# A change to a kernel

A Trainium2 kernel in raw Bass. Each change is traced through the code before it is run; then its result is given, and at the end why.

## The inputs

From the reference program:

~~~python
kernel_name = 'mk_adaln_d1_jaxref_r4_48d38d'
~~~

The reference program's inputs, by name, type and shape:

~~~text
L0_attn_x: float32 [4, 1024, 256]
L0_attn_w_qkv: float32 [768, 256]
L0_attn_b_qkv: float32 [768]
L0_attn_w_o: float32 [256, 256]
L0_attn_b_o: float32 [256]
L0_ffn_gate_weight: float32 [32, 256]
L0_ffn_e_score_correction_bias: float32 [32]
L0_ffn_experts_gate_up: float32 [32, 256, 256]
L0_ffn_experts_down: float32 [32, 256, 128]
L0_ffn_shared_gate_w: float32 [256, 256]
L0_ffn_shared_up_w: float32 [256, 256]
L0_ffn_shared_down_w: float32 [256, 256]
L0_c: float32 [4, 256]
L0_wmod: float32 [256, 1536]
~~~

## The kernel

This version passes the check below. Parts that the changes do not touch are left out, as marked.

~~~python
from contextlib import ExitStack
import concourse.bass as bass
from concourse import mybir
from concourse.alu_op_type import AluOpType as ALU
ACT = mybir.ActivationFunctionType
F32 = mybir.dt.float32
BF16 = mybir.dt.bfloat16
I32 = mybir.dt.int32
AX = mybir.AxisListType
P = 128
B, S, D = 4, 1024, 256
H, HD = 16, 16
T = B * S
KC = D // P
CH = 512
TPC = CH // P
CPB = S // CH
LN_EPS = 1e-5
# ... lines 19 to 27 stand in the diff
EPG = E // GROUPS
INTER = 128
SHARED = 256
# ... lines 31 to 34 left out
CAP = T + P
LIST_ROWS = E * CAP + E * P
TARGET = D + E
ROW = D + 2 * E
# ... lines 39 to 45 left out
    def __init__(self, eng, sem, base=0):
        self.eng, self.sem, self.count, self.links = eng, sem, base, 0
    def link(self, instruction):
        instruction.then_inc(self.sem, 1)
        self.count = self.count + 1
        self.links += 1
        self.eng.wait_ge(self.sem, self.count)
# ... lines 53 to 58 left out
        self.count = start + (end - first) * links
# ... lines 60 to 75 left out
def projection_phase(nc, env):
    NCH = B * CPB
    QKT = 2 * KC
    NARROW = 2 * D
    WIDE = 4 * D
    with ExitStack() as ctx:
        def sb(name, shape, dt):
            return ctx.enter_context(nc.sbuf_tensor(name, shape, dt))
        xin = sb("xin", [P, 2, TPC, D], F32)
# ... lines 85 to 95 left out
        parts = sb("parts", [P, QKT, 3, CH], BF16)
# ... lines 97 to 104 left out
        psT = ctx.enter_context(nc.psum_tensor("psT", [P, KC, CH], F32))
        psQK = ctx.enter_context(nc.psum_tensor("psQK", [P, QKT, CH], F32))
        psV = ctx.enter_context(nc.psum_tensor("psV", [P, 2, 2, D], F32))
# ... lines 108 to 172 left out
        def _(dve):
            LN_LINKS = 8
            def norm(c, b, u):
                chain = Chain(dve, ch, LN_LINKS * c)
                dve.wait_ge(x_in[u], 16 * (b + 1))
                for i in range(TPC):
                    ins = nc.vector.bn_stats(stats[:, u, i], xin[:, u, i])
# ... lines 180 to 215 left out
            def values(c, b, u):
                if isinstance(c, int) and c == 0:
                    dve.wait_ge(bv_in, 16)
                for n in range(2):
                    dve.wait_ge(v_done, 2 * c + n + 1)
                    if n == 0:
                        wait(dve, v_stored[u], 16 * NG * b)
                    nc.vector.tensor_tensor(
                        vst[:, u, 2 * n:2 * n + 2, :, 0:HD], psV[:, n].rearrange("p i (h d) -> p i h d", h=H),
                        env.bv_bc[:].rearrange("p (h d) -> p h d", h=H).unsqueeze(1).to_broadcast([P, 2, H, HD]),
                        ALU.add).then_inc(v_ok, 1)
# ... lines 227 to 288 left out
        def _(pe):
            def turn(c, u):
                pe.wait_ge(normed, c + 1)
                wait(pe, modulated, KC * c)
                for k in range(KC):
                    for i in range(TPC):
                        mm = nc.tensor.transpose(psT[:, k, i * P:(i + 1) * P], xhat[:, u, i, k * P:(k + 1) * P],
                                                 env.ident[:])
                    mm.then_inc(turned, 1)
            def queries_keys(c, u):
                pe.wait_ge(modulated, KC * (c + 1))
                for j in range(QKT):
# ... lines 301 to 303 left out
                    for k in range(KC):
                        mm = nc.tensor.matmul(psQK[:, j], env.wqkv[:, j // KC, k, (j % KC) * P:(j % KC) * P + P],
                                              hT[:, u, k], start=(k == 0), stop=(k == KC - 1))
                    mm.then_inc(qk_done, 1)
            def modulation():
                pe.wait_ge(silu, 1)
                pe.wait_ge(wmod_c_in, 16)
                for n in range(2):
                    for m in range(KC):
                        for k in range(KC):
                            at = (n * KC + m) * B
                            last = nc.tensor.matmul(psQK[:, 0, at:at + B],
# ... lines 316 to 319 left out
                for n in range(2):
                    for k in range(KC):
                        last = nc.tensor.matmul(psV[0:B, n].rearrange("b i d -> b (i d)"), scT[:, k],
# ... lines 323 to 325 left out
            def values(c, u):
                if isinstance(c, int) and c == 0:
                    pe.wait_ge(rows_ok, 1)
                for n in range(2):
                    wait(pe, v_ok, 2 * (c - 1) + n + 1)
                    for i in range(2):
                        for k in range(KC):
                            mm = nc.tensor.matmul(psV[:, n, i], hT[:, u, k, (2 * n + i) * P:(2 * n + i + 1) * P],
                                                  env.wqkv[:, 2, k, :], start=(k == 0), stop=(k == KC - 1))
                    mm.then_inc(v_done, 1)
# ... lines 336 to 346 left out
def attention_phase(nc, env):
    QH = S // 512
    STEPS = QH * KT
# ... lines 350 to 362 stand in the diff
        den = sb("den", [HG * HD, S // HD], F32)
        inverse = sb("inverse", [HG * HD, S // HD], F32)
        spare_to = sb("spare_to", [P, E, E], I32)
        piece_max = sb("piece_max", [P, HG * KT, 2], F32)
        row_max = sb("row_max", [P, HG * KT], F32)
        neg_max = sb("neg_max", [P, HG * KT], BF16)
        neg_max_t = sb("neg_max_t", [P, HG * KT], BF16)
        psE = ctx.enter_context(nc.psum_tensor("psE", [P, 2, 2, 512], F32))
        psM = ctx.enter_context(nc.psum_tensor("psM", [P, RING, 512], F32))
        psO = ctx.enter_context(nc.psum_tensor("psO", [P, 512], F32))
        (ones_ok, scored, exp_ok, summed, piece_done, piece_read, max_ready, max_stored, max_there, o_read,
         o_stored, den_in, inverted, inv_stored, ch) = (
            env.sem("att_" + n) for n in ("ones_ok", "scored", "exp_ok", "summed", "piece_done", "piece_read",
                                          "max_ready", "max_stored", "max_there", "o_read", "o_stored", "den_in", "inverted", "inv_stored",
                                          "chain"))
        loaded = [env.sem(f"att_loaded{g}") for g in range(NG)]
        pads_built, spare_in, const_in = (env.sem("att_" + n) for n in ("pads_built", "spare_in", "const_in"))
        def over_batches(eng, body):
            body(0, False)
# ... lines 382 to 399 stand in the diff
                sp.wait_ge(max_ready, group + 1)
# ... lines 401 to 408 stand in the diff
                    at = 2 * HD * j
                    sp.dma_start(env.o_d[bass.ds(b, 1), g * HG + j].rearrange("o r d a -> (o d) r a"),
                                 o_sb[at:at + HD]).then_inc(o_stored, 16)
                    sp.dma_start(env.den_d[bass.ds(b, 1), g, j], o_sb[at + HD:at + HD + 1]).then_inc(o_stored, 16)
            def load_sums(b, g):
                sp.wait_ge(o_stored, 16 * 2 * HG * (b * NG + g + 1))
                sp.dma_start(den[:], env.den_d[bass.ds(b, 1), g].rearrange("o j r a -> (o j r) a")).then_inc(den_in, 16)
# ... lines 416 to 419 left out
            def body(b, last):
                for g in range(NG):
                    first = isinstance(b, int) and b == 0 and g == 0
                    before = (b, g - 1) if g else (b - 1, NG - 1)
                    if not first:
                        load_sums(*before)
                        store_inverse(*before)
                    if not (last and g == NG - 1):
                        put_max(b * NG + g + 1, (g + 1) % NG)
                    if not last:
# ... lines 430 to 435 stand in the diff
            for to, of in ((env.wo, env.woT), (env.gate_w, env.gateT), (env.wsg, env.wsgT), (env.wsd, env.wsdT)):
                sp.dma_start(to[:], of.rearrange("(k p) n -> p k n", p=P)).then_inc(const_in, 16)
            sp.dma_start(env.bo_bc[:], env.bo_d.to_broadcast([P, D])).then_inc(const_in, 16)
            sp.dma_start(env.ebias[:], env.ebias_d.to_broadcast([P, E])).then_inc(const_in, 16)
# ... lines 440 to 451 left out
        def _(pool):
# ... lines 453 to 455 left out
            nc.gpsimd.iota(spare_to[:], [[P, E], [0, E]], base=T * TOPK + E * P, channel_multiplier=1
                           ).then_inc(pads_built, 1)
        @block.vector
        def _(dve):
# ... lines 460 to 466 stand in the diff
                dve.wait_ge(piece_read, PIECES * (group + 1))
                chain.link(nc.vector.tensor_tensor(row_max[:], piece_max[:, :, 0], piece_max[:, :, 1], ALU.max))
                chain.link(nc.vector.tensor_scalar(neg_max[:], row_max[:], -1.0, None, ALU.mult))
                wait(dve, max_stored, 4 * 16 * group)
                nc.vector.transpose(neg_max_t[:], neg_max[:]).then_inc(max_ready, 1)
            def invert(group):
                dve.wait_ge(den_in, 16 * (group + 1))
                wait(dve, inv_stored, 16 * group)
                nc.vector.reciprocal(inverse[:], den[:]).then_inc(inverted, 1)
            def body(b, last):
                for g in range(NG):
                    group = b * NG + g
                    more = not (last and g == NG - 1)
                    for n in range(PIECES):
                        if more:
                            piece_maximum(group + 1, n)
                        if n == PIECES * 3 // 4 and not (isinstance(group, int) and group == 0):
                            invert(group - 1)
# ... lines 485 to 491 stand in the diff
            over_batches(dve, body)
            invert(NGR - 1)
        @block.scalar
        def _(act):
            def copy_out(b, g, qh):
                act.wait_ge(summed, STEPS * (b * NG + g) + KT * (qh + 1))
                if qh == 0:
                    wait(act, o_stored, 16 * 2 * HG * (b * NG + g))
# ... lines 500 to 517 left out
            copy_out(B - 1, NG - 1, 1)
        @block.tensor
        def _(pe):
# ... lines 521 to 537 stand in the diff
                pe.wait_ge(exp_ok, 2 * (STEPS * group + s) + 2)
# ... lines 539 to 551 stand in the diff
                        share = (s + AHEAD) % STEPS
                        pieces = [] if last and to >= NG else list(pieces_of(share))
                        if pieces and share == 0:
                            pe.wait_ge(loaded[to % NG], 16 * LOADS * (b + 1 + to // NG))
# ... lines 556 to 559 left out
                        for n in pieces[1:2]:
                            piece(b * NG + to, to % NG, n)
                        if s:
                            weighted_values(group, g, s - 1)
                        elif not (isinstance(b, int) and b == 0 and g == 0):
# ... lines 565 to 571 stand in the diff
            pe.wait_ge(loaded[1], 16 * LOADS)
            for share in range(AHEAD):
                for n in pieces_of(share):
# ... lines 575 to 577 left out
def scatter_chunk(nc, env, u):
    for i in range(TPC):
        for j in range(TOPK):
            nc.gpsimd.indirect_dma_start(
                env.lists[:, :], bass.IndirectOffsetOnAxis(ap=env.slot6[:, u, i, j:j + 1], axis=0),
                env.rows[:, u, i, :], None).then_inc(env.scattered[u], 16)
# ... lines 584 to 589 stand in the diff
        def ps(name, shape, dt=F32):
            return ctx.enter_context(nc.psum_tensor(name, shape, dt))
# ... lines 592 to 597 stand in the diff
        stats = sb("stats2", [P, TPC, 6])
        mean, diff, var, std, rstd, newton, wsum, wrec, tok6 = (sb(n, [P, TPC]) for n in (
# ... lines 600 to 614 stand in the diff
        past = sb("past", [P, 2, WORD, E])
        past_n = sb("past_n", [P, 2, E])
        tile_no, tile_e, tile_w = (sb(n, [P, 2, WORD]) for n in ("tile_no", "tile_e", "tile_w"))
# ... lines 618 to 621 left out
        psX = ps("psX", [P, TPC, D])
        psT = ps("psT2", [P, KC, CH])
        psGP = ps("psGP", [P, 3 * TPC * E])
        psGU = ps("psGU", [P, 3, CH])
# ... lines 626 to 636 stand in the diff
        x_d = env.x.rearrange("(c i p) d -> c p i d", i=TPC, p=P)
        LOADS = 2 * KC + 1
# ... lines 639 to 644 left out
        def none_before(c):
            return isinstance(c, int) and c == 0
        @block.sync
        def _(sp):
# ... lines 649 to 659 left out
            def body(b, last):
                for u in range(CPB):
                    c = b * CPB + u
                    load(c, b, u)
                    part = bass.ds(c * (E // NCH), E // NCH)
# ... lines 665 to 670 left out
        @block.gpsimd
        def _(pool):
# ... lines 673 to 681 stand in the diff
                g.memset(shift_w[:, k:k + 1], float(1 << (EBITS * k))).then_inc(consts, 1)
# ... lines 683 to 703 stand in the diff
            a = nc.scalar
            def front(c, b, u):
# ... lines 706 to 729 left out
                    copy_rows(c, b, u)
            over_batches(act, body)
# ... lines 732 to 738 stand in the diff
                return ap.to_broadcast([P, *shape])
            def scale_out(b):
                wait(dve, projected, CPB * b)
                ga = env.modb[:, bass.ds(b, 1), 0, :]
                v.tensor_tensor(wo_g[:], wo[:], bc(ga, KC, D), ALU.mult)
                v.tensor_tensor(bo_g[:].unsqueeze(1), bo_bc[:].unsqueeze(1), ga, ALU.mult).then_inc(wo_ok, 1)
                dve.wait_ge(wo_ok, b + 1)
            def scale_shared(b):
                v.tensor_tensor(wsd_g[:], wsd[:], bc(env.modb[:, bass.ds(b, 1), 3, :], KC, D),
                                ALU.mult).then_inc(wsd_ok, 1)
# ... lines 749 to 756 stand in the diff
                v.tensor_copy(mean[:, 0:1], bo_bc[:, 0:1])
                for i in range(TPC):
                    ins_ = v.bn_stats(stats[:, i], tile(i))
                link(ins_)
# ... lines 761 to 763 left out
                for i in range(TPC):
                    ins_ = v.tensor_scalar(xhat[:, i], tile(i), mean[:, i:i + 1], rstd[:, i:i + 1], ALU.subtract,
                                           ALU.mult)
                link(ins_)
                link(v.tensor_tensor(xhat[:], xhat[:], bc(env.modb[:, bass.ds(b, 1), 2, :], TPC, D), ALU.mult))
                wait(dve, turned, KC * (c - 1))
                wait(dve, rows_ok, c - 1)
# ... lines 771 to 804 stand in the diff
                link(v.tensor_tensor(chosen[:], sc[:, u], sel[:], ALU.mult))
                link(v.tensor_reduce(wsum[:], chosen[:], AX.X, ALU.add))
                link(v.tensor_scalar(wsum[:], wsum[:], 1e-20, None, ALU.add))
                link(v.reciprocal(wrec[:], wsum[:]))
                wait(dve, scattered[u], 16 * TPC * TOPK * b)
                v.scalar_tensor_tensor(out=rows[:, u, :, D:TARGET], in0=chosen[:], scalar=ROUTED_SCALE,
                                       in1=bc(wrec[:].unsqueeze(2), TPC, E), op0=ALU.mult, op1=ALU.mult)
# ... lines 812 to 827 stand in the diff
                    dve.wait_ge(silu_ok, SC * c + m + 1)
                    dve.wait_ge(gu_done, 2 * (SC * c + m) + 2)
                    if m == 0:
                        wait(dve, y_done, c)
                    v.tensor_tensor(act_s[:, m], psGU[:, BANK["u", m]], silu[:, m], ALU.mult).then_inc(a_ok, 1)
            def add_shared(c):
# ... lines 834 to 842 stand in the diff
                    c = b * CPB + u
                    if u == 0:
                        scale_out(b)
                    front(c, b, u)
                    if not none_before(c):
                        add_shared(c - 1)
                        route(c - 1, b - 1 + u, (u + 1) % 2)
# ... lines 850 to 863 stand in the diff
            link(v.tensor_tensor(past[:], bc(need_cum[:].unsqueeze(1).unsqueeze(1), 2, WORD, E),
                                 bc(tile_no[:].unsqueeze(3), 2, WORD, E), ALU.is_le))
            v.tensor_reduce(tile_e[:], past[:], AX.X, ALU.add)
            link(v.tensor_tensor(past_n[:], past[:, :, WORD - 1], bc(need_f[:].unsqueeze(1), 2, E), ALU.mult))
# ... lines 868 to 874 left out
            with nc.allow_low_precision(reason="whole numbers below 2 ** 20"):
                v.tensor_reduce(table[:, :, 1], tile_w[:], AX.X, ALU.add).then_inc(table_ok, 1)
        @block.tensor
        def _(pe):
            t_ = nc.tensor
# ... lines 880 to 890 stand in the diff
                wait(pe, h2T_ok, KC * c)
                for k in range(KC):
                    for i in range(TPC):
                        mm = t_.transpose(psT[:, k, i * P:(i + 1) * P], h2[:, u, i, k * P:(k + 1) * P], env.ident[:])
                    mm.then_inc(turned, 1)
            def gate(c, u):
                pe.wait_ge(h2T_ok, KC * (c + 1))
                wait(pe, sc_ok, c)
                for i in range(TPC):
                    for k in range(KC):
                        mm = t_.matmul(logits[:, i * E:(i + 1) * E], h2T[:, u, k, i * P:(i + 1) * P], gate_w[:, k],
                                       start=(k == 0), stop=(k == KC - 1))
                mm.then_inc(gated, 1)
            def shared_in(c, u):
                for m in range(SC):
                    for n, what in enumerate(("g", "u")):
# ... lines 907 to 910 left out
                        for k in range(KC):
                            mm = t_.matmul(psGU[:, BANK[what, m]],
# ... lines 913 to 915 left out
            def shared_out(c, b):
# ... lines 917 to 922 left out
                for i in range(TPC):
                    for m in range(SC):
                        mm = t_.matmul(psX[:, i], act_s[:, m, i * P:(i + 1) * P], wsd_g[:, m], start=(m == 0),
                                       stop=(m == SC - 1))
                mm.then_inc(y_done, 1)
            def place(c):
# ... lines 929 to 936 stand in the diff
                    project(c, b, u)
                    if not none_before(c):
# ... lines 939 to 947 left out
def expert_phase(nc, env, block):
    DEEP = 8
    STEPS = TILES + 3
    with ExitStack() as ctx:
        def sb(name, shape, dt=F32):
            return ctx.enter_context(nc.sbuf_tensor(name, shape, dt))
# ... lines 954 to 956 left out
        rows = sb("ex_rows", [P, DEEP, ROW])
# ... lines 958 to 960 left out
        pair = sb("ex_pair", [P, DEEP, 2], I32)
        mark = env.lists_mark
        psX, psGU, psA, psY = (ctx.enter_context(nc.psum_tensor(n, [P, 2, 512], F32)) for n in (
# ... lines 964 to 969 left out
        env.landed = scattered
# ... lines 971 to 981 left out
        def exists(t):
            return not isinstance(t, int) or 0 <= t < TILES
        def experts(eng):
            words = {}
            def expert(t, u, back):
                k, n = divmod(u - back + WORD - 1, WORD)
                if isinstance(t, int):
                    key = (t - u) // DEEP, k
                else:
                    key = "round", k
                if key not in words:
                    words[key] = eng.value_load(place[0:1, bass.ds(t - u + WORD * k, 1), 1], min_val=0,
                                                max_val=(1 << EBITS * WORD) - 1)
                return (words[key] >> (EBITS * n)) & (E - 1)
            return expert
        @block.sync
        def _(sp):
# ... lines 999 to 1005 left out
            def body(t, u):
                if exists(t):
                    row = sp.value_load(place[0:1, bass.ds(t, 1), 0], min_val=0, max_val=LIST_ROWS - P)
                    wait(sp, x_done, t - DEEP + 1)
                    wait(sp, dest_ok, t - DEEP + 1)
                    sp.dma_start(rows[:, u], env.lists[bass.ds(row, P)]).then_inc(rows_in[u], 16)
            over_steps(sp, body)
        @block.tensor
# ... lines 1014 to 1019 stand in the diff
                    for k in range(KC):
                        mm = nc.tensor.transpose(psX[:, u % 2, k * P:(k + 1) * P], rows[:, u, k * P:(k + 1) * P],
                                                 env.ident[:])
                    mm.then_inc(x_done, 1)
                if exists(t - 1):
# ... lines 1025 to 1027 left out
                    wait(pe, act_ok, t - 2)
                    for k in range(KC):
                        mm = nc.tensor.matmul(psGU[:, n, 0:2 * INTER], xT[:, n, k * P:(k + 1) * P],
# ... lines 1031 to 1036 stand in the diff
                    nc.tensor.transpose(psA[:, u % 2, 0:P], act_e[:, u % 2], env.ident[:]).then_inc(a_done, 1)
                if exists(t - 3):
                    n = (u + 1) % 2
                    e = expert(t, u, 3)
                    pe.wait_ge(a_ok, t - 2)
# ... lines 1042 to 1068 left out
        def _(dve):
            expert = experts(dve)
# ... lines 1071 to 1113 left out
def combine_phase(nc, env, block):
    WIDE = 2
    NCH = T // P // WIDE
    BUFS = 4
    with ExitStack() as ctx:
        def sb(name, shape, dt=F32):
            return ctx.enter_context(nc.sbuf_tensor(name, shape, dt))
        six = sb("six", [P, BUFS, WIDE, TOPK, D])
        result = sb("result", [P, BUFS, WIDE, D])
        added, ch = (env.sem("co_" + n) for n in ("added", "chain"))
# ... lines 1124 to 1143 left out
        def _(dve):
            chain = Chain(dve, ch)
# ... lines 1146 to 1158 left out
def declare(nc, env, ctx):
    def sb(name, shape, dt):
        return ctx.enter_context(nc.sbuf_tensor(name, shape, dt))
    def dram(name, shape, dt):
        return nc.dram_tensor(name, shape, dt).ap()
    env.sem = lambda name: ctx.enter_context(nc.semaphore(name))
    env.ident = sb("ident", [P, P], F32)
    env.modc = sb("modc", [P, 2, KC, B], F32)
    env.modb = sb("modb", [P, B, 4, D], F32)
    env.mod_d = dram("modulation", (B, 4 * D), F32)
    env.qk_parts = dram("qk_parts", (2, 3, B, KC, P, S), BF16)
    env.v_d = dram("v_values", (B, NG, P, KT, HG * 2 * HD), F32)
    env.max_d = dram("maxima", (HG * KT, P // 32, 32), BF16)
    env.o_d = dram("o_sums", (B, H, HD, HD, S // HD), F32)
    env.inv_d = dram("inverse_sums", (B, H, HD, HD, S // HD), F32)
    env.den_d = dram("sums", (B, NG, HG, HD, S // HD), F32)
    env.lists = dram("lists", (LIST_ROWS, ROW), F32)
    env.table_d = dram("tile_table", (2 * P, 2), I32)
    env.results = dram("results", (RES_ROWS, D), F32)
def declare_projection(nc, env, ctx):
    env.wqkv = ctx.enter_context(nc.sbuf_tensor("wqkv", [P, 3, KC, D], F32))
    env.bqk = ctx.enter_context(nc.sbuf_tensor("bqk", [P, 2, KC], F32))
    env.bv_bc = ctx.enter_context(nc.sbuf_tensor("bv_bc", [P, D], F32))
def declare_routing(nc, env, ctx):
    for_sb = {"wo": [P, KC, D], "wsd": [P, KC, D], "bo_bc": [P, D], "gate_w": [P, KC, E], "ebias": [P, E],
              "wsg": [P, KC, 2 * SHARED], "pad_row": [P, ROW]}
    env.wo, env.wsd, env.bo_bc, env.gate_w, env.ebias, env.wsg, env.pad_row = (
        ctx.enter_context(nc.sbuf_tensor(name, shape, F32)) for name, shape in for_sb.items())
def declare_experts(nc, env, ctx):
    env.x2 = ctx.enter_context(nc.sbuf_tensor("x2", [P, T // P, D], F32))
    env.rows = ctx.enter_context(nc.sbuf_tensor("rows", [P, 2, TPC, ROW], F32))
    env.slot6 = ctx.enter_context(nc.sbuf_tensor("slot6", [P, 2, TPC, TOPK], I32))
    env.pad_slot = ctx.enter_context(nc.sbuf_tensor("pad_slot", [P, E], I32))
    env.scattered = [env.sem(f"scattered{u}") for u in range(CPB)]
    env.gu_w = ctx.enter_context(nc.sbuf_tensor("gu_w", [P, E, KC, 2 * INTER], F32))
    env.lists_mark = ctx.enter_context(nc.sbuf_tensor("lists_mark", [P, 2], F32))
    env.gu_in, env.pads_known, env.table_out = (env.sem(n) for n in ("gu_in", "pads_known", "table_out"))
# ... lines 1196 to 1237 left out
    env = Env()
    env.x, env.cT, env.wmod, env.wqkvT = aps["x"], aps["cT"], aps["wmod"], aps["wqkvT"]
    env.bqk_d, env.bv_d, env.woT, env.bo_d = aps["bqk_d"], aps["bv_d"], aps["woT"], aps["bo_d"]
    env.gateT, env.ebias_d, env.wsgT, env.wsdT = aps["gateT"], aps["ebias_d"], aps["wsgT"], aps["wsdT"]
    env.guT, env.downT = aps["guT"], aps["downT"]
    env.out = nc.dram_tensor("out_0_dram", (T, D), F32, kind="ExternalOutput").ap()
# ... lines 1244 to 1247 left out
~~~

## The check

Each version is built for the chip and then run in the instruction-level simulator with its race detector on. The run must end, and the outputs must be finite and agree with the reference within bounds. A version can fail by a data race, a semaphore race, a deadlock, NaN or inf, wrong values, a read of memory that it has not written, or a refusal by the build. The simulator fills memory that was never written with NaN and refuses most reads of bytes that still belong to an earlier tile.

## Change 1, to the kernel above

~~~diff
--- before.py
+++ after.py
@@ -19,9 +19,11 @@
 HG = 4
 NG = H // HG
 KT = S // P
-QROWS = 6 * HD
-Q_PART = (0, 0, 0, 1, 1, 2)
-K_PART = (0, 1, 2, 0, 1, 0)
+HALF = P // 2
+TERMS = 3
+QROWS = TERMS * HD
+Q_PART = ((0, 0, 1), (0, 1, 2))
+K_PART = ((0, 1, 0), (2, 1, 0))
 HI, MID, LO = range(3)
 E, TOPK = 32, 6
 GROUPS, TOPG = 8, 4
@@ -350,13 +352,14 @@
     PIECES = HG * (S // P) * 2
     RING = 3
     AHEAD = 3
-    LOADS = 13
+    LOADS = 2 * 2 * 2 * TERMS + 1
+    PAIRS = HG // 2
     NGR = B * NG
     with ExitStack() as ctx:
         def sb(name, shape, dt):
             return ctx.enter_context(nc.sbuf_tensor(name, shape, dt))
-        qa = [sb(f"q_rows{g}", [QROWS + 1, HG, S], BF16) for g in range(NG)]
-        ka = [sb(f"k_rows{g}", [QROWS + 1, HG, S], BF16) for g in range(NG)]
+        qa, qb, ka, kb = ([sb(f"{n}{g}", [P, PAIRS, S], BF16) for g in range(NG)]
+                          for n in ("q_main", "q_rest", "k_main", "k_rest"))
         va = [sb(f"v_cols{g}", [P, KT, HG * 2 * HD], F32) for g in range(NG)]
         probs = sb("probs", [P, 2, HG, 512], F32)
         o_sb = sb("o_sb", [P, HD, S // HD], F32)
@@ -382,18 +385,27 @@
             with eng.Fori(1, B - 1) as b:
                 body(b, False)
             body(B - 1, True)
+        def piece_at(n):
+            n, x = divmod(n, 2)
+            n, kh = divmod(n, 2)
+            h, qt = divmod(n, KT)
+            return x, h, qt, kh
         def pieces_of(n):
             return range(PIECES * n // STEPS, PIECES * (n + 1) // STEPS)
         block = ctx.enter_context(nc.Block())
         @block.sync
         def _(sp):
             def load(b, g):
-                for r in range(6):
-                    for n, (rows, part) in enumerate(((qa, Q_PART[r]), (ka, K_PART[r]))):
-                        sp.dma_start(
-                            rows[g][HD * r:HD * (r + 1)],
-                            env.qk_parts[n, part, bass.ds(b, 1), g // 2, (g % 2) * HG * HD:(g % 2 + 1) * HG * HD, :]
-                            .rearrange("o (h d) t -> (o d) h t", d=HD)).then_inc(loaded[g], 16)
+                for r in range(TERMS):
+                    for n, (rows, parts) in enumerate((((qa, qb), Q_PART), ((ka, kb), K_PART))):
+                        for x in range(2):
+                            for to, part in zip(rows, parts):
+                                at = HALF * x + HD * r
+                                of = ((g % 2) * HG + x * PAIRS) * HD
+                                sp.dma_start(
+                                    to[g][at:at + HD],
+                                    env.qk_parts[n, part[r], bass.ds(b, 1), g // 2, of:of + PAIRS * HD, :]
+                                    .rearrange("o (h d) t -> (o d) h t", d=HD)).then_inc(loaded[g], 16)
                 sp.dma_start(va[g][:], env.v_d[bass.ds(b, 1), g].rearrange("o p k n -> (o p) k n")
                              ).then_inc(loaded[g], 16)
             def put_max(group, g):
@@ -401,8 +413,11 @@
                 for n in range(P // 32):
                     sp.dma_start(env.max_d[:, n], neg_max_t[32 * n:32 * n + 32, :]).then_inc(max_stored, 16)
                 sp.wait_ge(max_stored, 4 * 16 * (group + 1))
-                sp.dma_start(qa[g][QROWS:QROWS + 1].rearrange("o h t -> o (h t)"),
-                             env.max_d.rearrange("h n r -> (h n r)").unsqueeze(0)).then_inc(max_there, 16)
+                for x in range(2):
+                    at = HALF * x + QROWS
+                    sp.dma_start(qa[g][at:at + 1].rearrange("o h t -> o (h t)"),
+                                 env.max_d[x * PAIRS * KT:(x + 1) * PAIRS * KT].rearrange("h n r -> (h n r)").unsqueeze(0)
+                                 ).then_inc(max_there, 16)
             def store(b, g):
                 sp.wait_ge(o_read, QH * (b * NG + g + 1))
                 for j in range(HG):
@@ -430,6 +445,7 @@
                         sp.wait_ge(summed, STEPS * (b * NG + g + 1))
                         load(b + 1, g)
                     store(b, g)
+            sp.wait_ge(ones_ok, 2 * NG)
             for g in range(NG):
                 load(0, g)
             put_max(0, 0)
@@ -460,7 +476,8 @@
             LINKS = 2
             def piece_maximum(group, n):
                 dve.wait_ge(piece_done, PIECES * group + n + 1)
-                nc.vector.tensor_reduce(piece_max[:].rearrange("p m k -> p (m k)")[:, n:n + 1], psM[:, n % RING], AX.X,
+                x, h, qt, kh = piece_at(n)
+                nc.vector.tensor_reduce(piece_max[:, (x * PAIRS + h) * KT + qt, kh:kh + 1], psM[:, n % RING], AX.X,
                                         ALU.max).then_inc(piece_read, 1)
             def finish(group):
                 chain = Chain(dve, ch, LINKS * group)
@@ -485,7 +502,9 @@
                     if more:
                         finish(group + 1)
             for g in range(NG):
-                nc.vector.memset(ka[g][QROWS:QROWS + 1], 1.0).then_inc(ones_ok, 1)
+                for x in range(2):
+                    at = HALF * x + HALF // 2
+                    nc.vector.memset(ka[g][at:at + HALF // 2], 1.0).then_inc(ones_ok, 1)
             for n in range(PIECES):
                 piece_maximum(0, n)
             finish(0)
@@ -521,17 +540,20 @@
             def piece(group, g, n):
                 used = n - RING if n >= RING else (-1, -3, -2)[n]
                 wait(pe, piece_read, PIECES * group + used + 1)
-                qt, h, kh = (n // 2) % KT, n // (2 * KT), n % 2
-                nc.tensor.matmul(psM[:, n % RING], qa[g][0:QROWS, h, qt * P:(qt + 1) * P],
-                                 ka[g][0:QROWS, h, kh * 512:(kh + 1) * 512], start=True, stop=True
+                x, h, qt, kh = piece_at(n)
+                rows = slice(HALF * x, HALF * x + QROWS)
+                nc.tensor.matmul(psM[:, n % RING], qa[g][rows, h, qt * P:(qt + 1) * P],
+                                 ka[g][rows, h, kh * 512:(kh + 1) * 512], start=True, stop=True
                                  ).then_inc(piece_done, 1)
             def scores(step, g, s, pair):
                 wait(pe, exp_ok, 2 * (step - 1) + pair + 1)
                 qh, kt = s // KT, s % KT
-                for i in range(2):
-                    h = 2 * pair + i
-                    mm = nc.tensor.matmul(psE[:, pair, i], ka[g][:, h, kt * P:(kt + 1) * P],
-                                          qa[g][:, h, qh * 512:(qh + 1) * 512], start=True, stop=True)
+                for q, k, rows in ((qa, ka, QROWS + 1), (qb, kb, QROWS)):
+                    for x in (0, 1) if pair == 0 else (1, 0):
+                        part = slice(HALF * x, HALF * x + rows)
+                        mm = nc.tensor.matmul(psE[:, pair, x], k[g][part, pair, kt * P:(kt + 1) * P],
+                                              q[g][part, pair, qh * 512:(qh + 1) * 512], start=(q is qa),
+                                              stop=(q is qb))
                 mm.then_inc(scored, 1)
             def weighted_values(group, g, s):
                 qh, kt = s // KT, s % KT
@@ -539,13 +561,14 @@
                 if kt == 0:
                     wait(pe, o_read, QH * group + qh)
                 for h in range(HG):
+                    x, pair = divmod(h, PAIRS)
                     mm = nc.tensor.matmul(psO[32 * h:32 * h + 32], va[g][:, kt, 32 * h:32 * h + 32],
-                                          probs[:, s % 2, h], start=(kt == 0), stop=(kt == KT - 1))
+                                          probs[:, s % 2, 2 * pair + x], start=(kt == 0), stop=(kt == KT - 1))
                 mm.then_inc(summed, 1)
             def body(b, last):
                 for g in range(NG):
                     group = b * NG + g
-                    pe.wait_ge(max_there, 16 * (group + 1))
+                    pe.wait_ge(max_there, 2 * 16 * (group + 1))
                     for s in range(STEPS):
                         step = STEPS * group + s
                         to = g + 1 + (s + AHEAD) // STEPS
@@ -565,7 +588,6 @@
                             weighted_values(group - 1, (g - 1) % NG, STEPS - 1)
                         for n in pieces[2:]:
                             piece(b * NG + to, to % NG, n)
-            pe.wait_ge(ones_ok, NG)
             pe.wait_ge(loaded[0], 16 * LOADS)
             for n in range(PIECES):
                 piece(0, 0, n)
@@ -584,6 +606,9 @@
 def route_phase(nc, env, block):
     NCH = B * CPB
     SC = SHARED // P
+    KEYS = 8
+    LOWEST = -3.0e38
+    STRUCK = -3.2e38
     with ExitStack() as ctx:
         def sb(name, shape, dt=F32):
             return ctx.enter_context(nc.sbuf_tensor(name, shape, dt))
@@ -592,6 +617,7 @@
         wo, wsd, bo_bc, gate_w, ebias, wsg = env.wo, env.wsd, env.bo_bc, env.gate_w, env.ebias, env.wsg
         wo_g, wsd_g = (sb(n, [P, KC, D]) for n in ("wo_g", "wsd_g"))
         bo_g = sb("bo_g", [P, D])
+        ones_row = sb("ones_row", [1, P])
         vals, inv, h2T = (sb(n, [P, 2, KC, CH]) for n in ("vals", "inv", "h2T"))
         xin, h2 = (sb(n, [P, 2, TPC, D]) for n in ("xin2", "h2"))
         xhat = sb("xhat2", [P, TPC, D])
@@ -600,15 +626,15 @@
             "mean2", "diff2", "var2", "std2", "rstd2", "newton2", "wsum", "wrec", "tok6"))
         rows, slot6, pad_slot, pad_row = env.rows, env.slot6, env.pad_slot, env.pad_row
         sc = sb("sc", [P, 2, TPC, E])
-        sfc, masked, slot, chosen, rank = (sb(n, [P, TPC, E]) for n in ("sfc", "masked", "slot", "chosen", "rank"))
-        gmax, gmask, top, top_f = (sb(n, [P, TPC, 8]) for n in ("gmax", "gmask", "top", "top_f"))
-        top_at = sb("top_at", [P, TPC, 8], mybir.dt.uint32)
-        gmatch = sb("gmatch", [P, TPC, GROUPS, TOPG])
-        hot, picked = (sb(n, [P, TPC, TOPK, E]) for n in ("hot", "picked"))
+        sfc, slot, chosen, rank = (sb(n, [P, TPC, E]) for n in ("sfc", "slot", "chosen", "rank"))
+        masked, unmasked = (sb(n, [P, TPC, E + KEYS - TOPK]) for n in ("masked", "unmasked"))
+        gmax, gleft = (sb(n, [P, TPC, GROUPS + KEYS - TOPG]) for n in ("gmax", "gleft"))
+        passed = sb("passed", [P, TPC, 1])
+        gmask, top, gkeys, keys = (sb(n, [P, TPC, KEYS]) for n in ("gmask", "top", "gkeys", "keys"))
         sel = sb("sel", [P, TPC, E], BF16)
-        count = sb("count", [P, TPC + 1, E])
-        iota_e, list_at, pad_at, need_f, need_cum, ones_e = (sb(n, [P, E]) for n in (
-            "iota_e", "list_at", "pad_at", "need_f", "need_cum", "ones_e"))
+        following, list_at, total, need_f, need_cum, ones_e = (sb(n, [P, E]) for n in (
+            "following", "list_at", "total", "need_f", "need_cum", "ones_e"))
+        pad_at = sb("pad_at", [P, 1])
         need_i = sb("need_i", [P, E], I32)
         before, ones = (sb(n, [P, P], BF16) for n in ("before", "ones"))
         mark = sb("mark", [P, 1])
@@ -626,11 +652,11 @@
         BANK = {("g", 0): 0, ("u", 0): 1, ("g", 1): 2, ("u", 1): 0}
         logits, psP = psGP[:, 0:TPC * E], psGP[:, TPC * E:]
         (varied, std_ok, vals_ok, projected, x2_ok, h2_ok, rows_ok, turned, h2T_ok, gated, sc_ok, sel_ok,
-         placed, routed, gu_done, silu_ok, a_ok, y_done, y_read, wo_ok, wsd_ok, consts, ch,
+         placed, placed_read, routed, gu_done, silu_ok, a_ok, y_done, y_read, wo_ok, wsd_ok, row_ok, consts, ch,
          table_ok, zeroed, marked) = (env.sem("rt_" + n) for n in (
             "varied", "std_ok", "vals_ok", "projected", "x2_ok", "h2_ok", "rows_ok", "turned", "h2T_ok",
-            "gated", "sc_ok", "sel_ok", "placed", "routed", "gu_done", "silu_ok", "a_ok", "y_done",
-            "y_read", "wo_ok", "wsd_ok", "consts", "chain",
+            "gated", "sc_ok", "sel_ok", "placed", "placed_read", "routed", "gu_done", "silu_ok", "a_ok", "y_done",
+            "y_read", "wo_ok", "wsd_ok", "row_ok", "consts", "chain",
             "table_ok", "zeroed", "marked"))
         ins = [env.sem(f"rt_in{u}") for u in range(CPB)]
         scattered = env.scattered
@@ -673,9 +699,9 @@
             g = nc.gpsimd
             floats = {"allow_small_or_imprecise_dtypes": True}
             g.memset(ones[:], 1.0).then_inc(consts, 1)
-            g.iota(iota_e[:], [[1, E]], base=0, channel_multiplier=0, **floats).then_inc(consts, 1)
-            g.iota(list_at[:], [[CAP, E]], base=0, channel_multiplier=0, **floats).then_inc(consts, 1)
-            g.iota(pad_at[:], [[CAP, E]], base=0, channel_multiplier=1, **floats).then_inc(consts, 1)
+            g.iota(following[:], [[CAP, E]], base=1, channel_multiplier=0, **floats).then_inc(consts, 1)
+            g.iota(list_at[:], [[CAP, E]], base=1, channel_multiplier=0, **floats).then_inc(consts, 1)
+            g.iota(pad_at[:], [[0, 1]], base=-1, channel_multiplier=1, **floats).then_inc(consts, 1)
             g.iota(tok6[:], [[TOPK * P - TOPK, TPC]], base=-1, channel_multiplier=TOPK, **floats).then_inc(consts, 1)
             g.iota(tile_no[:], [[P, 2], [1, WORD]], base=1 - WORD, channel_multiplier=1, **floats).then_inc(consts, 1)
             for k in range(WORD):
@@ -683,21 +709,14 @@
             pool.wait_ge(consts, CONSTS - 1)
             g.affine_select(out=before[:], in_=ones[:], compare_op=ALU.is_gt, fill=0.0, base=0, pattern=[[1, P]],
                             channel_multiplier=-1).then_inc(consts, 1)
-            def values(c, b, u):
-                pool.wait_ge(ins[u], 16 * LOADS * (b + 1))
-                g.tensor_tensor(vals[:, u], vals[:, u], inv[:, u], ALU.mult).then_inc(vals_ok, 1)
             def body(b, last):
                 for u in range(CPB):
                     c = b * CPB + u
-                    if not last:
-                        values(c + 2, b + 1, u)
                     pool.wait_ge(rows_ok, c + 1)
                     pool.wait_ge(routed, c + 1)
                     wait(pool, marked, c)
                     g.tensor_tensor(mark[:], pad_row[:, 0:1], pad_row[:, 0:1], ALU.add).then_inc(marked, 1)
                     scatter_chunk(nc, env, u)
-            for u in range(CPB):
-                values(u, 0, u)
             over_batches(pool, body)
         @block.scalar
         def _(act):
@@ -732,7 +751,7 @@
         @block.vector
         def _(dve):
             v = nc.vector
-            LINKS = 72
+            LINKS = 56
             chain = Chain(dve, ch)
             link = chain.link
             def bc(ap, *shape):
@@ -749,8 +768,6 @@
             def front(c, b, u):
                 def tile(i):
                     return env.x2[:, bass.ds(TPC * c + i, 1)].rearrange("p o d -> p (o d)")
-                dve.wait_ge(ins[u], 16 * LOADS * (b + 1))
-                link(v.tensor_tensor(xin[:, u], xin[:, u], bc(bo_g[:].unsqueeze(1), TPC, D), ALU.add))
                 dve.wait_ge(projected, c + 1)
                 v.tensor_tensor(env.x2[:, bass.ds(TPC * c, TPC)], psX[:], xin[:, u], ALU.add).then_inc(x2_ok, 1)
                 dve.wait_ge(x2_ok, c + 1)
@@ -771,34 +788,33 @@
                 v.tensor_tensor(h2[:, u], xhat[:], bc(env.modb[:, bass.ds(b, 1), 1, :], TPC, D),
                                 ALU.add).then_inc(h2_ok, 1)
                 dve.wait_ge(h2_ok, c + 1)
-            def best(of):
-                v.tensor_copy(top_f[:, :, 0:1], of[:, :, 0:1])
+            def values(c, b, u):
+                dve.wait_ge(ins[u], 16 * LOADS * (b + 1))
+                v.tensor_tensor(vals[:, u], vals[:, u], inv[:, u], ALU.mult).then_inc(vals_ok, 1)
+            def largest(of, width, count, keys):
+                v.tensor_copy(passed[:], of[:, :, 0:1])
                 for i in range(TPC):
-                    ins_ = v.max(top[:, i], of[:, i])
+                    ins_ = v.max(top[:, i], of[:, i, 0:width])
                 link(ins_)
-                v.tensor_copy(top_f[:, :, 0:1], of[:, :, 0:1])
+                link(v.tensor_copy(keys[:, :, 0:count], top[:, :, 0:count]))
+            def strike(of, keys, left):
+                v.tensor_copy(passed[:], of[:, :, 0:1])
                 for i in range(TPC):
-                    ins_ = v.max_index(top_at[:, i], top[:, i], of[:, i])
+                    ins_ = v.match_replace(left[:, i], keys[:, i], of[:, i], STRUCK)
                 link(ins_)
-                link(v.tensor_copy(top_f[:], top_at[:]))
             def route(c, b, u):
                 dve.wait_ge(sc_ok, c + 1)
                 link(v.tensor_tensor(sfc[:], sc[:, u], bc(ebias[:].unsqueeze(1), TPC, E), ALU.add))
-                link(v.tensor_reduce(gmax[:], sfc[:].rearrange("p i (g k) -> p i g k", g=GROUPS), AX.X, ALU.max))
-                best(gmax)
-                link(v.tensor_tensor(gmatch[:], bc(iota_e[:, 0:GROUPS].unsqueeze(1).unsqueeze(3), TPC, GROUPS, TOPG),
-                                     bc(top_f[:, :, 0:TOPG].unsqueeze(2), TPC, GROUPS, TOPG), ALU.is_equal))
-                link(v.tensor_reduce(gmask[:], gmatch[:], AX.X, ALU.max))
-                for i in range(TPC):
-                    ins_ = v.tensor_tensor(masked[:, i].rearrange("p (g k) -> p g k", g=GROUPS),
-                                           sfc[:, i].rearrange("p (g k) -> p g k", g=GROUPS),
-                                           bc(gmask[:, i].unsqueeze(2), GROUPS, EPG), ALU.mult)
-                link(ins_)
-                best(masked)
-                link(v.tensor_tensor(hot[:], bc(iota_e[:].unsqueeze(1).unsqueeze(1), TPC, TOPK, E),
-                                     bc(top_f[:, :, 0:TOPK].unsqueeze(3), TPC, TOPK, E), ALU.is_equal))
-                with nc.allow_low_precision(reason="zeros and ones"):
-                    v.tensor_reduce(sel[:], hot[:].rearrange("p i j e -> p i e j"), AX.X, ALU.max).then_inc(sel_ok, 1)
+                link(v.tensor_reduce(gmax[:, :, 0:GROUPS], sfc[:].rearrange("p i (g k) -> p i g k", g=GROUPS), AX.X, ALU.max))
+                largest(gmax, GROUPS, TOPG, gkeys)
+                strike(gmax, gkeys, gleft)
+                link(v.tensor_tensor(gmask[:], gmax[:, :, 0:GROUPS], gleft[:, :, 0:GROUPS], ALU.not_equal))
+                link(v.tensor_tensor(masked[:, :, 0:E].rearrange("p i (g k) -> p i g k", g=GROUPS),
+                                     sfc[:].rearrange("p i (g k) -> p i g k", g=GROUPS),
+                                     bc(gmask[:].unsqueeze(3), TPC, GROUPS, EPG), ALU.mult))
+                largest(masked, E, TOPK, keys)
+                strike(masked, keys, unmasked)
+                v.tensor_tensor(sel[:], masked[:, :, 0:E], unmasked[:, :, 0:E], ALU.not_equal).then_inc(sel_ok, 1)
                 dve.wait_ge(sel_ok, c + 1)
                 v.tensor_tensor_scan(rank[:].rearrange("p i e -> p (i e)"), ones[:, 0:TPC * E],
                                      sel[:].rearrange("p i e -> p (i e)"), 0.0, ALU.mult, ALU.add)
@@ -812,16 +828,15 @@
                 v.tensor_tensor(rows[:, u, :, TARGET:ROW].bitcast(I32), rank[:], bc(tok6[:].unsqueeze(2), TPC, E),
                                 ALU.add)
                 dve.wait_ge(placed, c + 1)
+                link(v.tensor_tensor(slot[:], psP[:, 0:TPC * E].rearrange("p (i e) -> p i e", i=TPC),
+                                     bc(following[:].unsqueeze(1), TPC, E), ALU.add))
+                v.tensor_tensor(following[:], psP[:, TPC * E:(TPC + 1) * E], following[:], ALU.add).then_inc(placed_read, 1)
+                link(v.tensor_tensor(slot[:], slot[:], sel[:], ALU.mult))
+                v.tensor_copy(passed[:], slot[:, :, 0:1])
                 for i in range(TPC):
-                    link(v.tensor_tensor(count[:, i + 1], psP[:, (TPC + i) * E:(TPC + i + 1) * E], count[:, i],
-                                         ALU.add))
-                link(v.tensor_tensor(slot[:], psP[:, 0:TPC * E].rearrange("p (i e) -> p i e", i=TPC),
-                                     count[:, 0:TPC], ALU.add))
-                link(v.tensor_tensor(slot[:], slot[:], bc(list_at[:].unsqueeze(1), TPC, E), ALU.add))
-                link(v.tensor_tensor(picked[:], hot[:], bc(slot[:].unsqueeze(2), TPC, TOPK, E), ALU.mult))
-                with nc.allow_low_precision(reason="whole numbers below 2 ** 24"):
-                    v.tensor_reduce(slot6[:, u], picked[:], AX.X, ALU.add).then_inc(routed, 1)
-                link(v.tensor_copy(count[:, 0], count[:, TPC]))
+                    ins_ = v.max(top[:, i], slot[:, i])
+                link(ins_)
+                v.tensor_scalar(slot6[:, u], top[:, :, 0:TOPK], -1.0, None, ALU.add).then_inc(routed, 1)
                 link(v.tensor_scalar(tok6[:], tok6[:], float(TOPK * CH), None, ALU.add))
             def multiply_shared(c):
                 for m in range(SC):
@@ -834,9 +849,11 @@
                 dve.wait_ge(y_done, c + 1)
                 x2 = env.x2[:, bass.ds(TPC * c, TPC)]
                 v.tensor_tensor(x2, psX[:], x2, ALU.add).then_inc(y_read, 1)
+            v.memset(ones_row[:], 1.0).then_inc(row_ok, 1)
             v.memset(ones_e[:], 1.0).then_inc(zeroed, 1)
-            v.memset(count[:, 0], 0.0).then_inc(zeroed, 1)
-            dve.wait_ge(zeroed, 2)
+            for fixed in (gmax[:, :, GROUPS:], masked[:, :, E:], gkeys[:], keys[:]):
+                v.memset(fixed, LOWEST).then_inc(zeroed, 1)
+            dve.wait_ge(zeroed, 5)
             dve.wait_ge(consts, CONSTS)
             def body(b, last):
                 for u in range(CPB):
@@ -850,14 +867,19 @@
                     if u == 0:
                         scale_shared(b)
                     multiply_shared(c)
+                    if not last:
+                        values(c + 2, b + 1, u)
+            for u in range(CPB):
+                values(u, 0, u)
             body(0, False)
             chain.loop(1, B - 1, LINKS, lambda b: body(b, False))
             body(B - 1, True)
             add_shared(NCH - 1)
             route(NCH - 1, B - 1, CPB - 1)
-            total = count[:, TPC]
-            v.tensor_tensor(pad_slot[:], total, pad_at[:], ALU.add).then_inc(env.pads_known, 1)
-            link(v.tensor_scalar(need_i[:], total, float(P - 1), None, ALU.add))
+            dve.wait_ge(placed_read, NCH)
+            v.tensor_tensor(pad_slot[:], following[:], bc(pad_at[:], E), ALU.add).then_inc(env.pads_known, 1)
+            link(v.tensor_tensor(total[:], following[:], list_at[:], ALU.subtract))
+            link(v.tensor_scalar(need_i[:], total[:], float(P - 1), None, ALU.add))
             link(v.tensor_scalar(need_i[:], need_i[:], P.bit_length() - 1, None, ALU.arith_shift_right))
             link(v.tensor_copy(need_f[:], need_i[:]))
             link(v.tensor_tensor_scan(need_cum[:], ones_e[:], need_f[:], 0.0, ALU.mult, ALU.add))
@@ -880,11 +902,13 @@
             def project(c, b, u):
                 pe.wait_ge(vals_ok, c + 1)
                 pe.wait_ge(wo_ok, b + 1)
+                if none_before(c):
+                    pe.wait_ge(row_ok, 1)
                 wait(pe, y_read, c - 1)
                 for i in range(TPC):
                     for m in range(KC):
-                        mm = t_.matmul(psX[:, i], vals[:, u, m, i * P:(i + 1) * P], wo_g[:, m], start=(m == 0),
-                                       stop=(m == KC - 1))
+                        t_.matmul(psX[:, i], vals[:, u, m, i * P:(i + 1) * P], wo_g[:, m], start=(m == 0), stop=False)
+                    mm = t_.matmul(psX[:, i], ones_row[:], bo_g[0:1, :], start=False, stop=True)
                 mm.then_inc(projected, 1)
             def turn(c, u):
                 pe.wait_ge(h2_ok, c + 1)
@@ -929,8 +953,14 @@
                 pe.wait_ge(sel_ok, c + 1)
                 wait(pe, routed, c)
                 flat = sel[:].rearrange("p i e -> p (i e)")
-                t_.matmul(psP[:, 0:TPC * E], before[:], flat, start=True, stop=True)
-                t_.matmul(psP[:, TPC * E:2 * TPC * E], ones[:], flat, start=True, stop=True).then_inc(placed, 1)
+                t_.matmul(psP[:, 0:TPC * E], before[:], flat, start=True, stop=False)
+                for i in range(TPC - 1):
+                    later = TPC - 1 - i
+                    t_.matmul(psP[:, (i + 1) * E:TPC * E].rearrange("p (i e) -> p i e", e=E), ones[:],
+                              sel[:, i:i + 1].to_broadcast([P, later, E]), start=False, stop=(later == 1))
+                for i in range(TPC):
+                    mm = t_.matmul(psP[:, TPC * E:(TPC + 1) * E], ones[:], sel[:, i], start=(i == 0), stop=(i == TPC - 1))
+                mm.then_inc(placed, 1)
             def body(b, last):
                 for u in range(CPB):
                     c = b * CPB + u
@@ -1014,6 +1044,8 @@
         def _(pe):
             expert = experts(pe)
             def body(t, u):
+                if u == 0 and exists(t - 1):
+                    expert(t, u, 1)
                 if exists(t):
                     wait_rows(pe, t, u)
                     wait(pe, x_ok, t - 1)
@@ -1031,6 +1063,8 @@
                                               gu_w[:, bass.ds(e, 1), k].rearrange("p o n -> p (o n)"),
                                               start=(k == 0), stop=(k == KC - 1))
                     mm.then_inc(gu_done, 1)
+                    if u + 1 < DEEP and exists(t):
+                        expert(t + 1, u + 1, 1)
                 if exists(t - 2):
                     pe.wait_ge(act_ok, t - 1)
                     wait(pe, a_ok, t - 3)
~~~

### Trace

1. Hunks in order, with what each touches.
 - Constants: six-term q/k rows become two sets of three (`QROWS` = 48), with `HALF` = 64.
 - Attention tiles: `qa, qb, ka, kb`, `LOADS` = 25, `PAIRS` = 2.
 - `piece_at`, `load`, `put_max`, plus an SP wait on `ones_ok`.
 - DVE: `piece_max` index and `ka` memsets. PE: `piece`, `scores`, `weighted_values`, the `max_there` wait; its `ones_ok` wait goes.
 - Routing tiles and semaphores: `ones_row`, `following`, `keys`, `placed_read`, `row_ok`.
 - Pool iotas; `values` moves from Pool to DVE; `LINKS` 72 to 56.
 - `front` loses the bias add and `project` gains a bias matmul.
 - `largest`/`strike` replace `best` and one-hots; slots come from `v.max`; `place` accumulates in PSUM; the tail uses `following`.
 - Expert PE: earlier `expert` calls.

2. Space. Old: 8 tiles of 4·1024 bf16 = 64 KiB per partition. New: 16 tiles of 2·1024 bf16 = 64 KiB. Routing drops `hot`, `picked`, `gmatch` and `count`, which outweigh the small additions.

3. Load counts and rows. The loops issue 3·2·2·2 = 24 DMAs plus `va`, so 25 = `LOADS`. For g=3, x=1: `of` = (4+2)·16 = 96, ending at 128, inside P. Each source is [16, 2, 1024], the destination's shape. Products: main gives parts (0,0), (0,1), (1,0) and rest gives (0,2), (1,1), (2,0), the same six as before.

4. Who writes partition 48 of `ka`, which `scores` reads through `QROWS + 1` = 49? The memset starts at 32 (96 for x=1) and covers 32 partitions, so rows 32..63 hold 1.0. The r=2 load then overwrites 32..47 and leaves 48. `sp.wait_ge(ones_ok, 2 * NG)` equals eight memset increments and precedes all loads. PE reaches the memset through `loaded`, so dropping its own wait loses no order. `qb`/`kb` are read on 48 rows only, all loaded.

5. Maxima. n=0,1,2,3,4 gives (x,h,qt,kh) = (0,0,0,0), (1,0,0,0), (0,0,0,1), (1,0,0,1), (0,0,1,0). n=63 gives (1,1,7,1), whose index is (2+1)·8+7 = 31, the last column. All 64 cells of `piece_max` are written before `finish`. `max_d[0:16]` and `max_d[16:32]` each hold 16·128 = 2048 values, filling two heads of 1024 on row 48 or 112. Pieces omit the small terms, so the subtracted maximum is approximate, but the same shift enters numerator and sum.

6. `max_there` rises by 32 per group and PE waits for `2 * 16 * (group + 1)`. Can group+1's DMAs fill that count early? `put_max` waits for `max_ready`, set after all pieces of group+1. The last of these are issued in group's body after the `max_there` wait. The same path orders the next overwrite of `max_d` after both reads. Closed.

7. PSUM. The Trainium skill's PSUM page forbids different row tiles writing one bank at the same time. `scores` sends x=0 to `psE[:, pair, 0]` and x=1 to `psE[:, pair, 1]`, each 512 fp32, one full bank. Row tile x always writes bank x of its pair. Main starts and rest accumulates, so no other start clears that bank between them. In `psM`, n and n+3 alternate x in one bank, but `piece_read` for n is awaited first. n=0, 1, 2 use the last group's 63, 61, 62, whose banks are 0, 1, 2. Starts at 0 and 64 with 49 rows fit 64-row tiles.

8. Heads. h = 2x + pair; scores go to `psE[:, pair, x]`. The exp lines are left out; their untouched contract puts pair, index at `probs[..., 2*pair + index]`. `divmod(h, PAIRS)` reads `2 * pair + x` against `va` columns 32h. Consistent.

9. Bias by matmul. `ones_row` [1,128] and `bo_g[0:1, :]` [1,256] start at partition 0 and add `bo_g` to every row. `row_ok` and `wo_ok` cover the writes. `projected` now rides the bias matmul, so `scale_out`'s wait covers the old `bo_g` read. Two i share a bank of `psX`; i=1's start clears bits only after i=0's three matmuls, and its data stays.

10. `values` on DVE. At the end of chunk c it waits for load c+2. Does that need something DVE does later? SP's load lines are left out; the old contents of slot u are finished by `projected` and `x2_ok` of chunk c, both met in `front(c)`. Nothing printed requires more. `values(0)` and `values(1)` run before the first body, so PE gets `vals_ok` and `front` gets `xin` after its `ins` wait.

11. `LINKS`. Per chunk the old printed count is front 4 and route 25, 29 in all; 72/2 = 36 leaves 7 in lines not shown. New: front 3, the 7, and route 10 for selection, 4 for weights, 4 for slots, total 28. Two chunks make 56. It agrees.

12. Selection. `gmax` has 12 columns, the last four −3e38; `gkeys` has four maxima plus four −3e38. The fillers match the four trailing columns, so only the chosen groups change, and `not_equal` gives ones there. `masked` has 34 columns and `keys` six plus two fillers. The five `zeroed` increments (one plus four memsets) match the wait. `largest` rewrites only the first four or six columns of the keys, so the fillers survive.

13. `place`. `before` gives ranks inside each tile. i=0, 1, 2 add tile totals to columns 32..127, 64..127 and 96..127, onto bits already set. Columns 0..95 never see `stop=True`; the PSUM page says setting `last_mm` has no observable effect on hardware. The totals' group then starts at column 128; clearing bits leaves the finished ranks alone. The next write waits for `routed`, after both DVE reads.

14. Slots. `following` = 1 + CAP·e + count, so every chosen slot is at least 1 and others become 0 after `sel`. The top eight of 32 hold the six chosen, and −1 restores the index. Values stay under about 136,000, exact in fp32. Order among the six is free: all six scatter the same row. `slot` reads `following` and is linked before the update. The final read waits for `placed_read` = 8. `pad_slot` = following + p − 1 and `total` = following − list_at match the old values. The Pool constants keep their number.

15. Expert prefetch. At u=0, back=1 the key is k=0, the word that step would load anyway. `expert(t + 1, u + 1, 1)` has the same t−u and so the same key and table row as the next step's call; `u + 1 < DEEP` stops a cross-round key. At t=0 neither call is made, and at t=1 `wait_rows` precedes the load.

16. Every printed suspicion closes. The riskiest new access is the paired row-tile accumulation into `psE`, closed by `psE[:, pair, x]` keeping each row tile in its own bank. The remaining doubt is SP's unseen load waits and builder details. The forecast is that the version passes.

Verdict before the run: it passes the check (chance of passing: 82 in 100).

### Result

The version passed the check. It also gave the right result on a Trainium2 chip.

## Why change 1 passed

A near version failed with a data race:

~~~text
RaceCondition: Single-core race (core 0)
WRITE(top) without proper synchronization with prior op WRITE(top) which is DVE instruction #1411, but this WRITE is only synchronized with DVE instructions through #1410.
Prior Instruction I-12540 : DVE TensorCopy wait:S[rt_chain]>=22 out=[dt.float32@top_set:[[32, 128], [8, 4]]] in=[dt.float32@gmax_set:[[48, 128], [12, 4]]] 
Current Instruction I-12541 : DVE Max out=[dt.float32@top_set:[[32, 128], [1, 8]]] in=[dt.float32@gmax_set:[[48, 128], [1, 8]]] 
~~~

From that version to this one:

~~~diff
--- before.py
+++ after.py
@@ -630,4 +630,5 @@
         masked, unmasked = (sb(n, [P, TPC, E + KEYS - TOPK]) for n in ("masked", "unmasked"))
         gmax, gleft = (sb(n, [P, TPC, GROUPS + KEYS - TOPG]) for n in ("gmax", "gleft"))
+        passed = sb("passed", [P, TPC, 1])
         gmask, top, gkeys, keys = (sb(n, [P, TPC, KEYS]) for n in ("gmask", "top", "gkeys", "keys"))
         sel = sb("sel", [P, TPC, E], BF16)
@@ -792,5 +793,5 @@
                 v.tensor_tensor(vals[:, u], vals[:, u], inv[:, u], ALU.mult).then_inc(vals_ok, 1)
             def largest(of, width, count, keys):
-                v.tensor_copy(top[:, :, 0:1], of[:, :, 0:1])
+                v.tensor_copy(passed[:], of[:, :, 0:1])
                 for i in range(TPC):
                     ins_ = v.max(top[:, i], of[:, i, 0:width])
@@ -798,5 +799,5 @@
                 link(v.tensor_copy(keys[:, :, 0:count], top[:, :, 0:count]))
             def strike(of, keys, left):
-                v.tensor_copy(left[:, :, 0:1], of[:, :, 0:1])
+                v.tensor_copy(passed[:], of[:, :, 0:1])
                 for i in range(TPC):
                     ins_ = v.match_replace(left[:, i], keys[:, i], of[:, i], STRUCK)
@@ -830,6 +831,7 @@
                 link(v.tensor_tensor(slot[:], psP[:, 0:TPC * E].rearrange("p (i e) -> p i e", i=TPC),
                                      bc(following[:].unsqueeze(1), TPC, E), ALU.add))
+                v.tensor_tensor(following[:], psP[:, TPC * E:(TPC + 1) * E], following[:], ALU.add).then_inc(placed_read, 1)
                 link(v.tensor_tensor(slot[:], slot[:], sel[:], ALU.mult))
-                v.tensor_tensor(following[:], psP[:, TPC * E:(TPC + 1) * E], following[:], ALU.add).then_inc(placed_read, 1)
+                v.tensor_copy(passed[:], slot[:, :, 0:1])
                 for i in range(TPC):
                     ins_ = v.max(top[:, i], slot[:, i])
~~~

The easiest place to break was the repeated spacer write `v.tensor_copy(passed[:], of[:, :, 0:1])`. It stands directly before the `v.max` or `v.match_replace` calls, with no wait between. `passed` is its own tile and nothing printed reads it, so the copy shares no written bytes with what follows. Before each next write of `passed`, a `link` on a later DVE instruction has been waited for.

In the near version the copy was `v.tensor_copy(top[:, :, 0:1], of[:, :, 0:1])`. Its output `[[32, 128], [8, 4]]` is column 0 of all four tiles of `top`, and the next instruction, `v.max`, writes `[1, 8]` there. The message names the pair: I-12540, DVE instruction #1411, and I-12541, ordered only through #1410. The first `link` came after the four `v.max` calls.

`strike` had the same overlap on `left`, likely the next report; not run. The deciding rule comes from the message: two overlapping DVE writes need a wait, even when adjacent on one queue. The Trainium skill's VectorE page measures stale same-engine read-after-write without a semaphore; it does not measure this write-after-write, so harm on the chip is unclear.

The counts agree too: `rt_chain` >= 22 is two fronts of 10 links plus the two links before `largest`.

The trace in hindsight. However, the place that broke the near version was never examined: step 1 leaves out `passed`, and steps 12 and 14 check columns and values of `largest`, `strike` and the slot `v.max` without asking which unlinked DVE writes overlap. Step 16 names the `psE` row tiles as riskiest, a sound closure but not the place that the near run broke.

Step 11 took 7 unseen front links by subtraction; the message's 22 = 10 + 10 + 2 confirms it, since 3 printed plus 7 is 10. Step 8 rested on the left-out exp lines and step 10 on the left-out SP load waits; the passing run settles both doubts for the simulator, and the stated chip result shows right values there.

To carry over. When a spacer or helper instruction is added on the Vector engine, check that its output bytes are disjoint from what the instructions up to the next wait read or write, or that a wait or an explicit drain stands between them.
